# A change to a kernel

A Trainium2 kernel in Tile. Each change is traced through the code before it is run; then its result is given, and at the end why.

## The inputs

The reference program's inputs, by name, type and shape:

~~~text
L0_attn_a_x: float32 [4, 1024, 256]
L0_attn_a_W_q: float32 [256, 256]
L0_attn_a_W_k: float32 [256, 256]
L0_attn_a_W_v: float32 [256, 256]
L0_attn_a_W_o: float32 [256, 256]
L0_attn_a_W_down_kv: float32 [256, 64]
L0_attn_a_W_up_k: float32 [64, 256]
L0_attn_a_W_up_v: float32 [64, 256]
L0_attn_b_Wq: float32 [256, 256]
L0_attn_b_Wv: float32 [256, 256]
L0_attn_b_Wg: float32 [256, 256]
L0_attn_b_Wo: float32 [256, 256]
L0_attn_b_beta: float32 [16]
L0_attn_b_ln_gamma: float32 [256]
L0_attn_b_ln_beta: float32 [256]
L0_ffn_gate_w: float32 [256, 8]
L0_ffn_w1: float32 [8, 256, 1024]
L0_ffn_w2: float32 [8, 1024, 256]
L1_attn_a_qkv_w: float32 [768, 256]
L1_attn_a_out_w: float32 [256, 256]
L1_attn_b_Wi: float32 [256, 256]
L1_attn_b_Wf: float32 [256, 256]
L1_attn_b_Wg: float32 [256, 256]
L1_attn_b_conv_i: float32 [256, 4]
L1_attn_b_conv_f: float32 [256, 4]
L1_attn_b_g_norm_weight: float32 [256]
L1_attn_b_Wo: float32 [256, 256]
L1_ffn_U1: float32 [256, 64]
L1_ffn_V1: float32 [64, 1024]
L1_ffn_b1: float32 [1024]
L1_ffn_U2: float32 [1024, 64]
L1_ffn_V2: float32 [64, 256]
L1_ffn_b2: float32 [256]
~~~

## The kernel

This version passes the check below. Parts that the changes do not touch are left out, as marked.

~~~python
from contextlib import ExitStack
import numpy as np
import concourse.bass as bass
import concourse.tile as tile
from concourse import mybir
from concourse._compat import with_exitstack
F32 = mybir.dt.float32
F32R = mybir.dt.float32r
BF16 = mybir.dt.bfloat16
U32 = mybir.dt.uint32
AF = mybir.ActivationFunctionType
ALU = mybir.AluOpType
AX = mybir.AxisListType
PSUM = bass.MemoryType.PSUM
B, S, D = 4, 1024, 256
NT = B * S
TT = S // 128
H, HD = 16, 16
CH = 512
NE, CAP, HID = 8, 256, 1024
DL = 64
FF, RANK = 1024, 64
LAMBDA = 0.01
EPS = 1e-5
# ... lines 25 to 30 stand in the diff
        nc = self.nc
        self.const = ctx.enter_context(tc.tile_pool(name="const", bufs=1))
        self.dram = ctx.enter_context(tc.tile_pool(name="dram", bufs=2, space=bass.MemoryType.DRAM))
        self.ident = self.const.tile([128, 128], F32, name="ident")
        nc.sync.dma_start(self.ident, t["ident"])
        self.power = self.const.tile([128, TT], F32, name="power")
# ... lines 37 to 42 stand in the diff
                self.to = {
                    (b, c): self.dram.tile([CH, D], F32, name=f"x{b}{c}") for b in range(B) for c in range(2)
                }
            else:
                self.to = self.halves_of(self.out)
            getattr(self, phase)()
            self.res = self.to
    def halves_of(self, x):
        return {(b, c): x[(2 * b + c) * CH : (2 * b + c + 1) * CH, :] for b in range(B) for c in range(2)}
    def pool(self, ctx, name, bufs, **kw):
        return ctx.enter_context(self.tc.tile_pool(name=name, bufs=bufs, reuse_waits="tile", **kw))
    def load(self, pool, name, shape, pattern=None, tag=None, **sizes):
        tl = pool.tile(shape, F32, name=f"{name}_sb", tag=tag or name)
        src = self.t[name]
        if pattern:
            src = src.rearrange(pattern, **sizes)
        self.nc.sync.dma_start(tl, src)
        return tl
    def split(self, pool, src, name):
        nc = self.nc
        hi = pool.tile(list(src.shape), F32R, name=f"{name}_hi")
        lo = pool.tile(list(src.shape), F32R, name=f"{name}_lo")
        nc.vector.tensor_copy(hi, src)
        nc.vector.tensor_tensor(lo, src, hi.bitcast(F32), ALU.subtract)
# ... lines 67 to 84 left out
    def stats(self, work, src):
        nc = self.nc
        n = src.shape[1]
        mv = work.tile([128, n, 2], F32, name="mv")
        for i in range(n):
            st = work.tile([128, 6], F32, name="st", bufs=4)
            nc.vector.bn_stats(st, src[:, i, :])
            nc.vector.bn_aggr(mv[:, i, :], st)
        return mv
    def inv_std(self, work, var, eps):
        nc = self.nc
        n = var.shape[1]
        ve = work.tile([128, TT], F32, name="ve")
        rs = work.tile([128, TT], F32, name="rs")
        nc.vector.tensor_scalar(ve[:, :n], var, eps, None, ALU.add)
        nc.gpsimd.tensor_tensor(rs[:, :n], ve[:, :n], self.power[:, :n], ALU.pow)
        return rs
    def residual(self, b, c, work, name="xr", bufs=None):
        x = work.tile([128, 4, D], F32, name=name, bufs=bufs)
        self.nc.sync.dma_start(x, self.res[b, c].rearrange("(n p) d -> p n d", p=128))
        return x
    def norm_tok(self, b, c, work):
        nc = self.nc
        xs = self.residual(b, c, work, "xi")
# ... lines 109 to 115 stand in the diff
    def flip(self, src, ps):
        for k in range(2):
            pt = ps()
            for i in range(4):
                self.nc.tensor.transpose(
                    pt[:, i * 128 : (i + 1) * 128], src[:, i, k * 128 : (k + 1) * 128], self.ident
                )
            yield k, pt
    def flip_parts(self, src, work, ps):
        nc = self.nc
        xh = work.tile([128, 2, CH], F32R, name="ch", bufs=self.cbufs)
        xl = work.tile([128, 2, CH], F32R, name="cl", bufs=self.cbufs)
        for k, pt in self.flip(src, ps):
            nc.scalar.copy(xh[:, k, :], pt)
            nc.vector.tensor_tensor(xl[:, k, :], pt, xh[:, k, :].bitcast(F32), ALU.subtract)
        return xh, xl
    def norm(self, b, c, work, ps):
        return self.flip_parts(self.norm_tok(b, c, work), work, ps)
    def add_out(self, b, c, work, mm, ps, bias=None):
        nc = self.nc
        xr = self.residual(b, c, work)
        if bias is not None:
            nc.gpsimd.tensor_tensor(xr, xr, bias.unsqueeze(1).to_broadcast([128, 4, D]), ALU.add)
        for i in range(0, 4, 2):
            po = ps()
            for j in range(2):
                mm(po[:, j * D : (j + 1) * D], slice((i + j) * 128, (i + j + 1) * 128))
            xs = xr[:, i : i + 2, :]
            nc.vector.tensor_tensor(xs, xs, po.rearrange("p (j d) -> p j d", j=2), ALU.add)
        nc.sync.dma_start(self.to[b, c].rearrange("(n p) d -> p n d", p=128), xr)
    def weave(self, main, side, share=1.0):
        done = 0
        for i, step in enumerate(main):
            step()
# ... lines 150 to 155 left out
    def spread(self, line, steps, start, end=None):
        for i, step in enumerate(steps):
            at = start if end is None else start + (end - start) * (i + 0.5) / len(steps)
            line.append((at, len(line), step))
    def play(self, line):
        for _, _, step in sorted(line, key=lambda e: e[:2]):
            step()
    def by_rows(self, head, tail):
        for step in head(0):
            step()
        for b in range(B):
            self.weave(tail(b), head(b + 1) if b + 1 < B else [])
    def retention(self):
        nc = self.nc
        with ExitStack() as ctx:
# ... lines 171 to 174 left out
            bank = lambda: pt.tile([128, CH], F32, name="bank")
            self.cbufs = 4
# ... lines 177 to 180 left out
            nc.vector.tensor_scalar(lam, lam, 0.5, 0.5, ALU.mult, ALU.add)
            half = p1.tile([128, 2, 2], F32, name="half")
            nc.vector.tensor_scalar(half, vec[:, :, 1:3], 0.5, None, ALU.mult)
            of = {}
            def recur(b, o):
                st = of[b]["st"] = p2.tile([128, S], F32, name="state")
                pv = self.pair(pp, wv, o, of[b]["x"])
                nc.vector.tensor_tensor_scan(st, lam[:, o : o + 1].to_broadcast([128, S]), pv, 0.0, ALU.mult, ALU.add)
            def read(b, o):
                pq = self.pair(pp, wq, o, of[b]["x"])
                nc.vector.tensor_tensor(of[b]["y"][:, o, :], pq, of[b]["st"], ALU.mult)
            def head(b):
                return self.gated_head(b, of, p2, bank, [recur, read, lambda b, o: self.gate(of[b], o, pp, wg, p2)])
            def scale(b, c):
# ... lines 195 to 197 left out
                for i in range(4):
                    nc.gpsimd.tensor_scalar(
                        yt[:, i, :], yt[:, i, :], mv[:, i, 0:1], rs[:, i : i + 1], ALU.subtract, ALU.mult
# ... lines 201 to 206 left out
        ps = pp.tile([128, 2, CH], F32, name="pj")
# ... lines 208 to 215 left out
    def gated_head(self, b, of, work, bank, parts):
# ... lines 217 to 220 left out
        steps = [start, lambda: normed(0), lambda: normed(1)]
# ... lines 222 to 260 left out
            bank = lambda: pt.tile([128, CH], F32, name="bank")
# ... lines 262 to 315 left out
            bank = lambda: pt.tile([128, CH], F32, name="bank")
# ... lines 317 to 362 left out
    def moe(self):
        nc, tc = self.nc, self.tc
        with ExitStack() as ctx:
# ... lines 366 to 369 left out
            pd = self.dram
            pt = self.pool(ctx, "moe_pt", 7, space=PSUM)
            bank = lambda: pt.tile([128, CH], F32, name="bank")
# ... lines 373 to 379 left out
            for pair in range(B // 2):
                vals = p2.tile([128, TT, 2 * NE, 5], BF16, name="vals")
                nc.vector.tensor_copy(vals[:, :, :, 0:2], place.unsqueeze(2).to_broadcast([128, TT, 2 * NE, 2]))
                rows = [pd.tile([S, D], F32, name=f"rows{i}") for i in range(2)]
# ... lines 384 to 403 left out
    def route(self, pair, m, gate, vals, rows, p1, p2, pt, bank):
        nc = self.nc
        R = 2 * NE
# ... lines 407 to 433 left out
        pr = p2.tile([128, TT, R], F32, name="pr")
# ... lines 435 to 456 left out
            nc.tensor.matmul(pc, lhsT=m["before"], rhs=flat(mask), start=True, stop=False)
# ... lines 458 to 472 left out
        above = compare(ALU.is_gt, least)
# ... lines 474 to 480 left out
        slot = p2.tile(tr, F32, name="slot")
        nc.vector.tensor_tensor(slot, rank(sel), sel, ALU.mult)
        pc = bank()[:, : R * 2 * 5].rearrange("p (r h v) -> p r h v", r=R, h=2)
        for r in range(R):
            hot = p2.tile([128, TT, CAP], BF16, name="hot", tag="hot")
            for t in range(TT):
                nc.vector.tensor_scalar(hot[:, t, :], m["iota"], slot[:, t, r : r + 1], None, ALU.is_equal)
            for h in range(2):
                for t in range(TT):
                    nc.tensor.matmul(
# ... lines 491 to 494 left out
                        stop=t == TT - 1,
# ... lines 496 to 499 left out
        nc.vector.tensor_tensor(idx, lists[:, :, :, 0], lists[:, :, :, 1], ALU.add)
        gates = p2.tile([128, R, 2], F32, name="gates")
        nc.vector.tensor_tensor(gates, lists[:, :, :, 2], lists[:, :, :, 3], ALU.add)
        nc.vector.tensor_tensor(gates, gates, lists[:, :, :, 4], ALU.add)
        return idx, gates
    def expert(self, e, rows, acc, idx, gates, p1, p2, bank):
# ... lines 506 to 508 left out
        for name, k in (("w1", 2), ("w2", NF)):
            parts = [p2.tile([128, k, HID * D // 128 // k], F32R, name=f"{name}{p}") for p in "hl"]
            src = t[name][e].rearrange("(k p) f -> p k f", p=128)
            for q in range(2):
                ks = slice(q * k // 2, (q + 1) * k // 2)
                raw = p2.tile([128, k // 2, HID * D // 128 // k], F32, name="raw", tag="raw")
                nc.sync.dma_start(raw, src[:, ks, :])
                nc.scalar.copy(parts[0][:, ks, :], raw)
                nc.gpsimd.tensor_tensor(parts[1][:, ks, :], raw, parts[0][:, ks, :].bitcast(F32), ALU.subtract)
            w.append(parts)
        w1, w2 = w
        xg = p2.tile([128, 4, D], F32, name="xg")
        for j in range(4):
            nc.gpsimd.indirect_dma_start(
                out=xg[:, j, :],
                out_offset=None,
                in_=rows[j // 2][:, :],
                in_offset=bass.IndirectOffsetOnAxis(ap=idx[:, j // 2 * NE + e, j % 2 : j % 2 + 1], axis=0),
            )
        x = self.flip_parts(xg, p2, bank)
        hh = p2.tile([128, NF, CH], F32R, name="hh", bufs=1)
        hl = p2.tile([128, NF, CH], F32R, name="hl", bufs=1)
        for f in range(NF):
            ps = bank()
            self.project(ps, w1, slice(f * 128, (f + 1) * 128), x)
            h = p2.tile([128, CH], F32, name="h", tag="h", bufs=3)
# ... lines 535 to 537 left out
        for i in range(2):
# ... lines 539 to 552 left out
            for h in range(2):
                y = p2.tile([128, D], F32, name="yg", bufs=4)
                g = gates[:, i * NE + e, h : h + 1]
                nc.scalar.activation(y, ps[:, h * D : (h + 1) * D], AF.Copy, scale=g)
                nc.gpsimd.indirect_dma_start(
# ... lines 558 to 560 left out
                    in_offset=None,
                    compute_op=ALU.add,
                )
    def attention_decay(self):
        nc, tc = self.nc, self.tc
        with ExitStack() as ctx:
            p1 = self.pool(ctx, "at1", 1)
            pd = self.dram
            pm = self.pool(ctx, "at_pm", 2, space=PSUM)
            ps3 = self.pool(ctx, "at_ps", 3, space=PSUM)
            pav = self.pool(ctx, "at_av", 1, space=PSUM)
            pair_ps = lambda: pm.tile([128, 2 * CH], F32, name="mxp")
# ... lines 573 to 579 stand in the diff
                wuv = self.split(p1, self.load(p2, "a_wuv", [128, D], tag="stage"), "wuv")
                wkvd = self.latent_weight(p1, p2, bank)
            fall = self.load(p1, "fall", [128, S])
            grow = self.load(p1, "grow", [128, S])
# ... lines 584 to 594 stand in the diff
                v = p2.tile([128, CH], F32, name="v", tag="v")
                if scale == 1.0:
                    nc.vector.tensor_tensor(v, ps, table[:, at], ALU.mult)
                else:
                    nc.vector.scalar_tensor_tensor(v, ps, scale, table[:, at], ALU.mult, ALU.mult)
                hi = p2.tile([128, CH], F32R, name="vh")
                lo = p2.tile([128, CH], F32R, name="vl")
                nc.scalar.copy(hi, v)
                nc.gpsimd.tensor_tensor(lo, v, hi.bitcast(F32), ALU.subtract)
                for p, src in (("h", hi), ("l", lo)):
                    nc.sync.dma_start(of[b]["d"][name + p][o * 128 : (o + 1) * 128, at], src.bitcast(F32))
            def normed(b, c):
                of[b]["x", c] = self.norm(b, c, p2, bank)
            def queries(b, c, o):
                ps = bank()
                self.project(ps, wq, slice(o * 128, (o + 1) * 128), of[b]["x", c])
                keep(b, "qf", o, c, ps, fall, 1.0 / 16)
                keep(b, "qb", o, c, ps, grow, 1.0 / 16)
            def latent(b, c):
                ps = bank()
                self.project(ps, wkvd, slice(0, 128), of[b]["x", c])
                of[b]["lat", c] = self.stack(ps, p2, "lat")
            def keys(b, c, o):
                ps = bank()
                self.by_stack(ps, [(w[r, o * 128 : (o + 1) * 128], of[b]["lat", c][r, :]) for w, r in self.halves(wuk)])
                keep(b, "kf", o, c, ps, grow, 1.0)
                keep(b, "kb", o, c, ps, fall, 1.0)
            def values(b, c, i):
                ps = bank()
                for j in range(2):
                    ts = slice((2 * i + j) * 128, (2 * i + j + 1) * 128)
# ... lines 626 to 628 left out
                kt = 4 * c + 2 * i
                nc.scalar.copy(self.value_cols(b, kt), ps.rearrange("p (k h d) -> p k h d", k=2, h=H))
            def prepare(b):
                steps = [lambda: start(b)]
                later = []
                for c in range(2):
                    steps.append(lambda c=c: normed(b, c))
                    steps.append(lambda c=c: latent(b, c))
                    for o in range(2):
                        to = steps if o == 0 else later
                        to.append(lambda c=c, o=o: keys(b, c, o))
                        to.append(lambda c=c, o=o: queries(b, c, o))
# ... lines 641 to 658 stand in the diff
                else:
# ... lines 660 to 688 stand in the diff
                if i < 0:
                    self.strips(ps, [(CH, *f, q0)])
                elif i > 3:
# ... lines 692 to 762 stand in the diff
    def value_cols(self, b, kt):
        va = self.va[b % 2][:, kt : kt + 2, : H * 17]
# ... lines 765 to 793 stand in the diff
            if rest and width:
                todo.append((width, lo, *rest))
            lo += width
        for width, lo, w, x, at in sorted(todo, key=lambda a: a[0]):
            if width == 128:
                to = ps[:, min(lo, CH - 256) : min(lo, CH - 256) + 256] if lo + 256 > CH else ps[:, lo : lo + 256]
                rhs = x[:, at : at + 128].unsqueeze(1).to_broadcast([64, 2, 128])
                self.nc.tensor.matmul(to.rearrange("p (a b) -> p a b", a=2), lhsT=w, rhs=rhs, start=True, stop=True)
            else:
                self.nc.tensor.matmul(
                    ps[:, lo : lo + width], lhsT=w, rhs=x[:, at : at + width], start=True, stop=True
                )
    def stack(self, ps, work, name):
        nc = self.nc
        st = work.tile([128, CH], F32R, name=name)
        nc.scalar.copy(st, ps)
        nc.vector.tensor_tensor(st[64:, :], ps[64:, :], st[64:, :].bitcast(F32), ALU.subtract)
        return st
    def halves(self, w):
        return ((w[0], slice(0, 128)), (w[1], slice(0, 64)))
    def by_stack(self, out, parts):
        for n, (w, x) in enumerate(parts):
            self.nc.tensor.matmul(out, lhsT=w, rhs=x, start=n == 0, stop=n == len(parts) - 1)
    def latent_weight(self, p1, p2, bank):
# ... lines 818 to 820 left out
        wv = self.load(p2, "a_wv", [128, 2, D], "(k p) n -> p k n", tag="stage", p=128)
        nc.vector.tensor_tensor(ws, ws, wv, ALU.add)
        ps = bank()
        for o in range(2):
            for k in range(2):
                nc.tensor.matmul(
                    ps[:, o * 128 : (o + 1) * 128],
                    lhsT=ws[:, k, o * 128 : (o + 1) * 128],
                    rhs=wd[:, k, :],
                    start=k == 0,
                    stop=k == 1,
                )
# ... lines 833 to 854 stand in the diff
            p1 = self.pool(ctx, "wn1", 1)
            ps3 = self.pool(ctx, "wn_ps", 3, space=PSUM)
            pt3 = self.pool(ctx, "wn_pt", 3, space=PSUM)
            pav = self.pool(ctx, "wn_av", 2, space=PSUM)
            bank = lambda: ps3.tile([128, CH], F32, name="sc")
            tbank = lambda: pt3.tile([128, CH], F32, name="pt")
            self.cbufs = 2
            with ExitStack() as setup:
                p2 = self.pool(setup, "wn_set", 2)
                raw = self.load(p2, "r_wq", [128, 2, D], "(k p) n -> p k n", tag="stage", p=128)
                nc.vector.tensor_scalar(raw, raw, -(HD**-0.5), None, ALU.mult)
                wq = self.split(p1, raw, "r_wq")
                wk, wv, wo = (self.weight(p1, p2, f"r_{n}", D) for n in ("wk", "wv", "wo"))
            cos = self.load(p1, "cos", [128, S])
            sin = self.load(p1, "sin", [128, S])
# ... lines 870 to 874 left out
            T = [{n: p1.tile([128, 2, S], F32R, name=f"T{n}{i}") for n in "qk"} for i in range(2)]
            va = [p1.tile([128, TT, H * 17 + 15], F32, name=f"va{i}") for i in range(2)]
            vg = [p1.tile([16, H, 32], F32, name=f"vg{i}") for i in range(2)]
            for i in range(2):
                for n in "qk":
                    nc.gpsimd.memset(T[i][n].bitcast(F32), 0.0)
# ... lines 881 to 883 left out
            def start(b):
                of[b] = {
                    "d": {n + p: self.dram.tile([D, S], F32, name=f"r{n}{p}") for n in "qk" for p in "hl"},
                    "on": p2.tile([128, TT, D], F32, name="on"),
                    "sg": p2.tile([128, TT, H, 4], F32, name="sg"),
                    "ng": p2.tile([128, TT, H], F32, name="ng"),
                }
                nc.gpsimd.memset(of[b]["sg"][:, :2], BIG)
            def turned(b, c, o, n, w):
                at = slice(c * CH, (c + 1) * CH)
                ps = bank()
                self.project(ps, w, slice(o * 128, (o + 1) * 128), of[b]["x"])
                v = p2.tile([128, CH], F32, name="v")
                sh = p2.tile([128, CH], F32, name="sh")
                nc.vector.tensor_tensor(v, ps, cos[:, at], ALU.mult)
                nc.vector.stream_shuffle(sh, ps, [i ^ 1 for i in range(32)])
                nc.gpsimd.tensor_tensor(sh, sh, sin[:, at], ALU.mult)
                nc.gpsimd.tensor_tensor(v, v, sh, ALU.add)
                hi = p2.tile([128, CH], F32R, name=f"{n}h", bufs=3)
                lo = p2.tile([128, CH], F32R, name=f"{n}l", bufs=3)
                nc.scalar.copy(hi, v)
                nc.gpsimd.tensor_tensor(lo, v, hi.bitcast(F32), ALU.subtract)
                of[b][n, o] = hi, lo
                for p, src in (("h", hi), ("l", lo)):
                    nc.sync.dma_start(of[b]["d"][n + p][o * 128 : (o + 1) * 128, at], src.bitcast(F32))
                if n == "k" and c == 0:
                    of[b]["kg", o] = kg = [p2.tile([128, H, 4], F32R, name=f"kg{o}{p}") for p in "hl"]
                    for to, src in zip(kg, (hi, lo)):
                        nc.vector.tensor_tensor(
                            to,
                            src[:, :4].bitcast(F32).unsqueeze(1).to_broadcast([128, H, 4]),
                            of_head[:, o, :].unsqueeze(2).to_broadcast([128, H, 4]),
                            ALU.mult,
                        )
            def first_keys(b, c):
# ... lines 919 to 926 left out
                sb = p2.tile([64, CH], F32, name="sgc", bufs=1)
                nc.scalar.copy(sb, ps[:64, :])
                ps = bank()
                for i in range(4):
                    nc.tensor.transpose(ps[:, i * 64 : (i + 1) * 64], sb[:, i * 128 : (i + 1) * 128], self.ident[:64, :64])
                f = 2 if c == 0 else 0
                sg = of[b]["sg"][:, 4 * c : 4 * c + 4]
                nc.scalar.copy(sg[:, f:], ps[:, f * 64 : 256].rearrange("p (t h k) -> p t h k", h=H, k=4))
                nc.vector.tensor_reduce(of[b]["ng"][:, 4 * c : 4 * c + 4, :], sg, AX.X, ALU.min)
            def values(b, c, i):
                ps = bank()
                for j in range(2):
                    self.project_tok(
                        ps[:, j * D : (j + 1) * D], of[b]["x"], slice((2 * i + j) * 128, (2 * i + j + 1) * 128), wv
                    )
                kt = 4 * c + 2 * i
                to = va[b % 2][:, kt : kt + 2, : H * 17].rearrange("p k (h d) -> p k h d", d=17)[:, :, :, :HD]
                nc.scalar.copy(to, ps.rearrange("p (k h d) -> p k h d", k=2, h=H))
# ... lines 945 to 955 left out
            def prepare(b):
                steps = [lambda: start(b)]
                for c in range(2):
                    steps.append(lambda c=c: normed(b, c))
                    for n, w in (("k", wk), ("q", wq)):
                        for o in range(2):
                            steps.append(lambda c=c, o=o, n=n, w=w: turned(b, c, o, n, w))
                    steps.append(lambda c=c: first_keys(b, c))
                    for i in range(2):
                        steps.append(lambda c=c, i=i: values(b, c, i))
                return [*steps, lambda: first_values(b)]
            def fetch(b, g, n):
                for name in "qk":
                    for i, part in enumerate("hhl" if name == "q" else "hlh"):
                        src = of[b]["d"][name + part][64 * g : 64 * g + 64, :].rearrange("(p r) t -> r p t", p=2)
                        nc.sync.dma_start(T[n % 2][name][i:128:4, :, :].bitcast(F32), src)
            def scores(b, g, n, qt):
                k0 = max(qt - 1, 0) * 128
                width = 128 if qt == 0 else 256
                mask = masks[:, 0:1, :] if qt == 0 else masks[:, 1:3, :] if qt == 1 else masks[:, 3:5, :]
                mask = mask.rearrange("p a t -> p (a t)")
                if qt % 4 == 0:
                    of[b, g] = {"nm": p2.tile([128, 4, 4], F32, name="nm")}
                nm = of[b, g]["nm"]
                pr = of[b, g][qt] = p2.tile([128, 4, 256], F32, name="pr", bufs=3)
                for i in range(2):
                    ps = bank()
                    r = slice(64 * i, 64 * i + 64)
                    for p in range(2):
                        nc.tensor.matmul(
                            ps[:, p * 256 : (p + 1) * 256],
                            lhsT=T[n % 2]["q"][r, p, qt * 128 : (qt + 1) * 128],
                            rhs=T[n % 2]["k"][r, p, k0 : k0 + 256],
# ... lines 989 to 991 left out
                    for p in range(2):
                        j = 2 * p + i
                        low = nm[:, qt % 4, j : j + 1]
                        ts = p2.tile([128, 256], F32, name="ts", bufs=4)
                        nc.vector.tensor_tensor_reduce(
                            out=ts[:, :width], in0=ps[:, p * 256 : p * 256 + width], in1=mask, op0=ALU.add, op1=ALU.min,
                            scale=1.0, scalar=of[b]["ng"][:, qt, 4 * g + j : 4 * g + j + 1], accum_out=low,
                        )
                        nc.scalar.activation(pr[:, j, :width], ts[:, :width], AF.Exp, scale=-1.0, bias=low)
            def weigh(b, g, n, qt):
                qc, i = qt // 4, qt % 4
                if i == 0:
                    of[b, g]["av"] = pav.tile([128, CH], F32, name="av")
                av, pr = of[b, g]["av"], of[b, g][qt]
                kts = [0] if qt == 0 else [qt - 1, qt]
                prt = p2.tile([128, 4, 256], F32, name="prt", bufs=3)
                for p in range(2):
                    ps = tbank()
                    for j in range(2):
                        for a in range(len(kts)):
                            nc.tensor.transpose(
                                ps[:, j * 256 + a * 128 : j * 256 + (a + 1) * 128],
                                pr[:, 2 * p + j, a * 128 : (a + 1) * 128],
                                self.ident,
                            )
                    w = 128 * len(kts)
                    src = ps.rearrange("p (j t) -> p j t", j=2)[:, :, :w]
                    to = prt[:, 2 * p : 2 * p + 2, :w]
                    if p == 0:
                        nc.scalar.copy(to, src)
                    else:
                        nc.vector.tensor_copy(to, src)
                for a, kt in enumerate(kts):
                    for j in range(4):
                        h = 4 * g + j
                        nc.tensor.matmul(
                            av[32 * j : 32 * j + 32, i * 128 : (i + 1) * 128],
                            lhsT=va[b % 2][:, kt, 17 * h : 17 * h + 32],
                            rhs=prt[:, j, a * 128 : (a + 1) * 128],
                            start=i == 0 and a == 0,
                            stop=False,
                        )
            def first(b, g, n, qc):
                nm = of[b, g]["nm"]
                t = p2.tile([128, 4, 4, 4], F32, name="tg")
                nc.gpsimd.tensor_tensor(
                    t,
                    of[b]["sg"][:, 4 * qc : 4 * qc + 4, 4 * g : 4 * g + 4, :],
                    nm.unsqueeze(3).to_broadcast([128, 4, 4, 4]),
# ... lines 1041 to 1043 left out
                ps = tbank()
                for i in range(4):
                    nc.tensor.transpose(
                        ps[:16, i * 128 : (i + 1) * 128], t[:, i].rearrange("p j k -> p (j k)"), self.ident
                    )
                pg = p2.tile([16, CH], F32, name="pg", bufs=1)
                nc.scalar.copy(pg, ps[:16, :])
                av = of[b, g]["av"]
                nc.tensor.matmul(
                    av,
                    lhsT=vg[b % 2][:, 4 * g : 4 * g + 4, :].rearrange("p h d -> p (h d)"),
                    rhs=pg,
# ... lines 1056 to 1062 stand in the diff
                    for i in range(5):
                        if i < 4:
                            steps.append(lambda qt=4 * qc + i: scores(b, g, n, qt))
                        if i > 0:
                            steps.append(lambda qt=4 * qc + i - 1: weigh(b, g, n, qt))
                    steps.append(lambda qc=qc: first(b, g, n, qc))
                return steps
            def finish(b):
                for c in range(2):
                    z = self.flip_parts(of[b]["on"][:, 4 * c : 4 * c + 4, :], p2, bank)
                    self.add_out(b, c, p2, lambda po, at: self.project_tok(po, z, at, wo), bank)
            groups = [(b, g) for b in range(B) for g in range(4)]
            for step in prepare(0):
                step()
            for n in range(2):
                fetch(*groups[n], n)
            prep = []
            for n, (b, g) in enumerate(groups):
                if g == 0 and b + 1 < B:
                    prep = prepare(b + 1)
                take = -(-len(prep) // max(3 - g, 1))
                now, prep = prep[:take], prep[take:]
                self.weave(attend(b, g, n), now)
                if n + 2 < len(groups):
                    fetch(*groups[n + 2], n + 2)
                if g == 3:
                    finish(b)
# ... lines 1090 to 1093 left out
def _constants():
    c = {}
    i = np.arange(128)
    c["ident"] = np.eye(128)
# ... lines 1098 to 1100 left out
    c["place"] = np.stack(np.broadcast_arrays(i[:, None], 128 * np.arange(TT)[None, :]), 2)
    t = np.arange(S) - S // 2
    c["grow"], c["fall"] = (np.broadcast_to(np.exp(s * LAMBDA * t), (128, S)) for s in (1, -1))
    off = i[:, None] - i[None, :]
    c["diag"] = np.exp(-2 * LAMBDA * np.stack([np.maximum(off, 0), np.maximum(-off, 0)], 1))
    inv = (1.0 / ROPE_BASE ** (np.arange(0, HD, 2, dtype=np.float32) / np.float32(HD))).astype(np.float32)
    freqs = np.outer(np.arange(S, dtype=np.float32), inv)
    emb = np.concatenate([freqs, freqs], -1).astype(np.float64).T
    c["cos"] = np.tile(np.cos(emb), (8, 1))
    c["sin"] = np.tile(np.sin(emb) * np.where(np.arange(HD) % 2 == 0, -1.0, 1.0)[:, None], (8, 1))
    own, before, first = i[None, :] <= i[:, None], i[None, :] >= i[:, None], i[None, :] < N_GLOBAL
    c["masks"] = np.where(np.stack([own, before | first, own, before, own], 1), 0.0, BIG)
    h = np.arange(H)
    c["of_head"] = i[:, None, None] // HD + 8 * np.arange(2)[None, :, None] == h[None, None, :]
# ... lines 1115 to 1117 left out
    return {k: np.ascontiguousarray(v, dtype=np.float32) for k, v in c.items()}
def _layout(i):
# ... lines 1120 to 1122 left out
    o["a_wk"], o["a_wv"] = i[a + "W_k"].T, i[a + "W_v"].T
# ... lines 1124 to 1126 left out
    for k in ("q", "v", "g", "o"):
        o["b_w" + k] = i[b + "W" + k].T
    o["b_vec"] = np.stack([np.repeat(i[b + "beta"], HD), i[b + "ln_gamma"], i[b + "ln_beta"]], 1)
    for n, w in zip("qkv", i[r + "qkv_w"].reshape(3, D, D)):
        o["r_w" + n] = w.T
    o["r_wo"] = i[r + "out_w"].T
# ... lines 1133 to 1137 left out
    o["b1"] = i[lr + "b1"].reshape(FF // 128, 128).T
    o["b2"] = i[lr + "b2"].reshape(1, D)
    return o
def kernel(**inputs):
# ... lines 1142 to 1146 left out
    for name, v in {**_layout({k: np.asarray(v) for k, v in inputs.items()}), **_constants()}.items():
# ... lines 1148 to 1155 left out
~~~

## The check

Each version is built for the chip and then run in the instruction-level simulator with its race detector on. The run must end, and the outputs must be finite and agree with the reference within bounds. A version can fail by a data race, a semaphore race, a deadlock, NaN or inf, wrong values, a read of memory that it has not written, or a refusal by the build. The simulator fills memory that was never written with NaN and refuses most reads of bytes that still belong to an earlier tile. Tile gives a tile its slot at its first write; tiles of one tag take their slots in the order in which the code first writes them, while other ready work may be reordered; a deadlock over slots is found when the kernel is built.

## Change 1, to the kernel above

~~~diff
--- before.py
+++ after.py
@@ -25,6 +25,7 @@
 N_GLOBAL = 4
 ROPE_BASE = 10000.0
 BIG = 1e30
+LEAD = 1.4
 class Model:
     def __init__(self, ctx, tc, t, out):
         self.tc, self.nc, self.t, self.out = tc, tc.nc, t, out
@@ -37,6 +38,7 @@
         nc.gpsimd.memset(self.power, -0.5)
         self.res = self.halves_of(t["x"])
         self.cbufs = 2
+        self.scaler = nc.gpsimd
     def run(self, phases):
         for i, phase in enumerate(phases):
             if i + 1 < len(phases):
@@ -109,7 +111,7 @@
         mv = self.stats(work, xs)
         rs = self.inv_std(work, mv[:, :, 1], EPS)
         for i in range(4):
-            nc.vector.tensor_scalar(
+            self.scaler.tensor_scalar(
                 xs[:, i, :], xs[:, i, :], mv[:, i, 0:1], rs[:, i : i + 1], ALU.subtract, ALU.mult
             )
         return xs
@@ -573,7 +575,7 @@
             bank = lambda: ps3.tile([128, CH], F32, name="sc")
             with ExitStack() as setup:
                 p2 = self.pool(setup, "at_set", 2)
-                self.groups(p1, p2, pd)
+                self.groups(p1, p2)
                 wq = self.weight(p1, p2, "a_wq", D)
                 wo = self.weight(p1, p2, "a_wo", D)
                 wuk = self.split(p1, self.load(p2, "a_wuk", [128, D], tag="stage"), "wuk")
@@ -584,11 +586,10 @@
             diag = self.load(p1, "diag", [128, 2, 128])
             p2 = self.pool(ctx, "at2", 2)
             of = {}
-            self.cbufs = 2
+            self.cbufs = 1
             def start(b):
                 of[b] = {
                     "d": {n + p: pd.tile([D, S], F32, name=f"d{n}{p}") for n in ("qf", "qb", "kf", "kb") for p in "hl"},
-                    "on": p1.tile([128, TT, D], F32, name="on"),
                 }
             def keep(b, name, o, c, ps, table, scale):
                 at = slice(c * CH, (c + 1) * CH)
@@ -641,18 +642,18 @@
                     for i in range(2):
                         later.append(lambda c=c, i=i: values(b, c, i))
                 return steps, later
-            def fetch(b, g, n):
-                self.fetch(g, n, of[b]["d"], ("qf", "qb", "kf", "kb"))
-            def maximum(b, g, n, qt, j):
-                T = self.T[n % 2]
-                r, p, qs = slice(64 * (j % 2), 64 * (j % 2) + 64), j // 2, slice(qt * 128, (qt + 1) * 128)
+            def fetch(m):
+                self.fetch(m, of[m // 8]["d"], ("qf", "qb", "kf", "kb"))
+            def maximum(m, qc, i, j):
+                T = self.T[m % 4]
+                qt = 4 * qc + i
+                r, qs = slice(64 * j, 64 * j + 64), slice(qt * 128, (qt + 1) * 128)
                 if j == 0:
-                    of[b, g, qt] = p2.tile([128, 4, 128], F32, name="dgs", bufs=12)
-                f = (T["qf"][r, p, qs], T["kf"][r, p, :])
-                k = (T["qb"][r, p, qs], T["kb"][r, p, :])
+                    of["dg", m, qt] = p2.tile([128, 2, 128], F32, name="dgs", bufs=14)
+                f = (T["qf"][r, qs], T["kf"][r, :])
+                k = (T["qb"][r, qs], T["kb"][r, :])
                 ps = pair_ps()
-                i = qt % 4
-                if qt < 4:
+                if qc == 0:
                     self.strips(ps[:, :CH], [((4 - i) * 128, *k, qt * 128), (i * 128, *f, 0)])
                     self.strips(ps[:, CH:], [(CH, *k, CH)])
                     dg, rest = ps[:, :128], ps[:, 128:]
@@ -660,29 +661,29 @@
                     self.strips(ps[:, :CH], [(CH, *f, 0)])
                     self.strips(ps[:, CH:], [((3 - i) * 128, *k, (qt + 1) * 128), ((i + 1) * 128, *f, CH)])
                     dg, rest = ps[:, -128:], ps[:, :-128]
-                mp = of[b, g]["mp"]
+                mp = of["mp", m, qc]
                 nc.vector.tensor_tensor_reduce(
-                    out=of[b, g, qt][:, j, :], in0=dg, in1=diag[:, qt // 4, :], op0=ALU.mult, op1=ALU.max,
+                    out=of["dg", m, qt][:, j, :], in0=dg, in1=diag[:, qc, :], op0=ALU.mult, op1=ALU.max,
                     scale=1.0, scalar=-BIG, accum_out=mp[:, j, i, 0:1],
                 )
                 nc.vector.tensor_reduce(mp[:, j, i, 1:2], rest, AX.X, ALU.max)
-            def shift(b, g, n, qc):
-                nm = p2.tile([128, 4, 4], F32, name="nm")
-                nc.vector.tensor_reduce(nm, of[b, g]["mp"], AX.X, ALU.max, negate=True)
-                self.max_rows(nm, n, qc, p2, bank, ("qf", "qb"))
+            def shift(m, qc):
+                nm = p2.tile([128, 2, 4], F32, name="nm")
+                nc.vector.tensor_reduce(nm, of["mp", m, qc], AX.X, ALU.max, negate=True)
+                self.max_rows(nm, m, qc, p2, bank, ("qf", "qb"))
                 for i in range(4):
-                    dg = of[b, g, 4 * qc + i]
-                    nc.gpsimd.tensor_tensor(dg, dg, nm[:, :, i].unsqueeze(2).to_broadcast([128, 4, 128]), ALU.add)
-            def maxima(b, g, n, qc):
+                    dg = of["dg", m, 4 * qc + i]
+                    nc.gpsimd.tensor_tensor(dg, dg, nm[:, :, i].unsqueeze(2).to_broadcast([128, 2, 128]), ALU.add)
+            def maxima(m, qc):
                 def start():
-                    of[b, g] = {"mp": p2.tile([128, 4, 4, 2], F32, name="mp")}
-                steps = [lambda i=i, j=j: maximum(b, g, n, 4 * qc + i, j) for i in range(4) for j in range(4)]
-                return [start, *steps, lambda: shift(b, g, n, qc)]
-            def score(b, g, n, qc, kt, j):
-                T = self.T[n % 2]
-                r, p, ks = slice(64 * (j % 2), 64 * (j % 2) + 64), j // 2, slice(kt * 128, (kt + 1) * 128)
-                f = (T["kf"][r, p, ks], T["qf"][r, p, :])
-                k = (T["kb"][r, p, ks], T["qb"][r, p, :])
+                    of["mp", m, qc] = p2.tile([128, 2, 4, 2], F32, name="mp")
+                steps = [lambda i=i, j=j: maximum(m, qc, i, j) for i in range(4) for j in range(2)]
+                return [start, *steps, lambda: shift(m, qc)]
+            def score(m, qc, kt, j):
+                T = self.T[m % 4]
+                r, ks = slice(64 * j, 64 * j + 64), slice(kt * 128, (kt + 1) * 128)
+                f = (T["kf"][r, ks], T["qf"][r, :])
+                k = (T["kb"][r, ks], T["qb"][r, :])
                 q0 = qc * CH
                 ps = bank()
                 i = kt - 4 * qc
@@ -692,71 +693,78 @@
                     self.strips(ps, [(CH, *k, q0)])
                 else:
                     self.strips(ps, [(i * 128, *k, q0), (128,), ((3 - i) * 128, *f, q0 + (i + 1) * 128)])
-                    nc.tensor.transpose(ps[:, i * 128 : (i + 1) * 128], of[b, g, kt][:, j, :], self.ident)
+                    nc.tensor.transpose(ps[:, i * 128 : (i + 1) * 128], of["dg", m, kt][:, j, :], self.ident)
                 pr = p2.tile([128, CH], F32, name="pr", bufs=8)
                 nc.scalar.activation(pr, ps, AF.Exp)
                 return pr
-            def attend(b, g, n, qc):
-                order = [*range(4 * qc, 4 * qc + 4), *(kt for kt in range(TT) if kt // 4 != qc)]
+            def attend(t):
+                pairs = [(m, qc) for m, qc in ((t - 1, 1), (t, 0)) if 0 <= m < 8 * B]
+                order = {
+                    qc: [*range(4 * qc, 4 * qc + 4), *(kt for kt in range(TT) if kt // 4 != qc)] for qc in range(2)
+                }
                 waiting = []
                 st = {}
-                def weigh(kt, prs):
-                    if kt == order[0]:
+                def weigh(s, prs):
+                    if s == 0:
                         st["av"] = pav.tile([128, CH], F32, name="av")
-                    for j in range(4):
+                    for (m, qc, j), pr in prs:
+                        r = 64 * (m % 2) + 32 * j
                         nc.tensor.matmul(
-                            st["av"][32 * j : 32 * j + 32, :],
-                            lhsT=self.value_lhs(b, kt, 4 * g + j),
-                            rhs=prs[j],
-                            start=kt == order[0],
-                            stop=kt == order[-1],
+                            st["av"][r : r + 32, :],
+                            lhsT=self.value_lhs(m // 8, order[qc][s], 2 * (m % 8) + j),
+                            rhs=pr,
+                            start=s == 0,
+                            stop=s == TT - 1,
                         )
-                    if kt == order[-1]:
-                        self.divide(st["av"], of[b]["on"][:, 4 * qc : 4 * qc + 4, 64 * g : 64 * g + 64], p2, bank)
-                def step(kt):
-                    waiting.append((kt, [score(b, g, n, qc, kt, j) for j in range(4)]))
+                    if s == TT - 1:
+                        to = {}
+                        for m, qc in pairs:
+                            b = m // 8
+                            if (b, qc) not in of:
+                                of[b, qc] = p2.tile([128, 4, D], F32, name="on", bufs=3)
+                            to[m % 2] = of[b, qc][:, :, 32 * (m % 8) : 32 * (m % 8) + 32]
+                        self.divide(st["av"], to, p2, bank)
+                def step(s):
+                    prs = [((m, qc, j), score(m, qc, order[qc][s], j)) for j in range(2) for m, qc in pairs]
+                    waiting.append((s, prs))
                     if len(waiting) > 1:
                         weigh(*waiting.pop(0))
-                return [*(lambda kt=kt: step(kt) for kt in order), lambda: weigh(*waiting.pop(0))]
+                return [*(lambda s=s: step(s) for s in range(TT)), lambda: weigh(*waiting.pop(0))]
             def finish(b, c):
-                z = self.flip_parts(of[b]["on"][:, 4 * c : 4 * c + 4, :], p2, bank)
+                z = self.flip_parts(of[b, c], p2, bank)
                 self.add_out(b, c, p2, lambda po, at: self.project_tok(po, z, at, wo), bank)
             line = []
-            for n in range(4 * B):
-                b, g = n // 4, n % 4
-                if g == 0:
-                    first, later = prepare(b)
-                    if b == 0:
-                        self.spread(line, first, -5, -4)
-                        self.spread(line, later, -2.5, -0.5)
-                    else:
-                        self.spread(line, first, 8 * b - 8, 8 * b - 4)
-                        self.spread(line, later, 8 * b - 4, 8 * b - 0.5)
-                self.spread(line, [lambda b=b, g=g, n=n: fetch(b, g, n)], max(2 * n - 2, n - 4))
+            for b in range(B):
+                first, later = prepare(b)
+                if b == 0:
+                    self.spread(line, first, -5, -4)
+                    self.spread(line, later, -1.5, -0.1)
+                else:
+                    self.spread(line, first, 8 * b - 8, 8 * b - 4)
+                    self.spread(line, later, 8 * b - 4, 8 * b - 0.5)
+                for c in range(2):
+                    self.spread(line, [lambda b=b, c=c: finish(b, c)], 8 * b + 8.4 + c)
+            for m in range(8 * B):
+                self.spread(line, [lambda m=m: fetch(m)], max(m - 2, 0.1 * m - 3.5))
                 for qc in range(2):
-                    u = 2 * n + qc
-                    self.spread(line, maxima(b, g, n, qc), u - 1.5, u - 0.5)
-                    self.spread(line, attend(b, g, n, qc), u, u + 1)
-                if g == 3:
-                    self.spread(line, [lambda b=b, c=c: finish(b, c) for c in range(2)], 8 * b + 8.2, 8 * b + 8.8)
+                    self.spread(line, maxima(m, qc), m + qc - LEAD, m + qc - LEAD + 1)
+            for t in range(8 * B + 1):
+                self.spread(line, attend(t), t, t + 1)
             self.play(line)
-    def groups(self, p1, setup, pd):
-        nc = self.nc
-        self.T = [
-            {n: p1.tile([128, 2, S], F32R, name=f"T{n}{i}") for n in ("qf", "qb", "kf", "kb")} for i in range(2)
-        ]
+    def groups(self, p1, setup):
+        nc = self.nc
+        self.T = [{n: p1.tile([128, S], F32R, name=f"T{n}{i}") for n in ("qf", "qb", "kf", "kb")} for i in range(4)]
         ones4 = setup.tile([4, S], F32, name="ones4", bufs=1)
-        zeros4 = setup.tile([4, 2 * S], F32, name="zeros4", bufs=1)
+        zeros4 = setup.tile([4, S], F32, name="zeros4", bufs=1)
         nc.vector.memset(ones4, 1.0)
         nc.vector.memset(zeros4, 0.0)
-        self.zeros = pd.tile([4, 2, S], F32, name="zeros", bufs=1)
-        nc.sync.dma_start(self.zeros, zeros4.rearrange("p (a t) -> p a t", a=2))
+        self.zeros = self.dram.tile([4, S], F32, name="zeros", bufs=1)
+        nc.sync.dma_start(self.zeros, zeros4)
         for T in self.T:
-            for n, tl in T.items():
-                nc.gpsimd.memset(tl.bitcast(F32), 0.0)
+            for i, (n, tl) in enumerate(T.items()):
+                (nc.gpsimd if i % 2 else nc.vector).memset(tl.bitcast(F32), 0.0)
                 if n[0] == "k":
-                    for p in range(2):
-                        nc.sync.dma_start(tl[3:128:32, p, :].bitcast(F32), ones4)
+                    nc.sync.dma_start(tl[3:128:32, :].bitcast(F32), ones4)
         self.va = [p1.tile([128, TT, H * 17 + 15], F32, name=f"va{i}") for i in range(2)]
         for va in self.va:
             nc.gpsimd.memset(va, 1.0)
@@ -765,29 +773,29 @@
         return va.rearrange("p k (h d) -> p k h d", d=17)[:, :, :, :HD]
     def value_lhs(self, b, kt, h):
         return self.va[b % 2][:, kt, 17 * h : 17 * h + 32]
-    def fetch(self, g, n, d, names):
-        nc = self.nc
+    def fetch(self, m, d, names):
+        nc = self.nc
+        ch = 32 * (m % 8)
         for name in names:
-            tl = self.T[n % 2][name]
+            tl = self.T[m % 4][name]
             if name[0] == "q":
-                nc.sync.dma_start(tl[3:128:32, :, :].bitcast(F32), self.zeros)
+                nc.sync.dma_start(tl[3:128:32, :].bitcast(F32), self.zeros)
             for i, part in enumerate("hhl" if name[0] == "q" else "hlh"):
-                src = d[name + part][64 * g : 64 * g + 64, :].rearrange("(p r) t -> r p t", p=2)
-                nc.sync.dma_start(tl[i:128:4, :, :].bitcast(F32), src)
-    def max_rows(self, nm, n, qc, work, bank, names):
-        nc = self.nc
-        both = work.tile([128, 4, 2, 4], F32R, name="both")
+                nc.sync.dma_start(tl[i:128:4, :].bitcast(F32), d[name + part][ch : ch + 32, :])
+    def max_rows(self, nm, m, qc, work, bank, names):
+        nc = self.nc
+        both = work.tile([128, 2, 2, 4], F32R, name="both")
         nc.vector.tensor_copy(both[:, :, 0, :], nm)
         nc.vector.tensor_tensor(both[:, :, 1, :], nm, both[:, :, 0, :].bitcast(F32), ALU.subtract)
         ps = bank()
-        nc.tensor.transpose(ps[:32, :128], both.bitcast(F32).rearrange("p j h q -> p (j h q)"), self.ident)
-        rows = work.tile([32, 128], F32R, name="rows")
-        nc.scalar.copy(rows, ps[:32, :128])
-        dr = self.dram.tile([32, 128], F32, name="dr")
+        nc.tensor.transpose(ps[:16, :128], both.bitcast(F32).rearrange("p j h q -> p (j h q)"), self.ident)
+        rows = work.tile([16, 128], F32R, name="rows")
+        nc.scalar.copy(rows, ps[:16, :128])
+        dr = self.dram.tile([16, 128], F32, name="dr", bufs=4)
         nc.sync.dma_start(dr, rows.bitcast(F32))
-        src = dr.rearrange("(p x q) t -> x p (q t)", p=2, x=4)
+        src = dr.rearrange("(x q) t -> x (q t)", x=4)
         for name in names:
-            nc.sync.dma_start(self.T[n % 2][name][3:128:32, :, qc * CH : (qc + 1) * CH].bitcast(F32), src)
+            nc.sync.dma_start(self.T[m % 4][name][3:128:32, qc * CH : (qc + 1) * CH].bitcast(F32), src)
     def strips(self, ps, parts):
         lo, todo = 0, []
         for width, *rest in parts:
@@ -833,22 +841,25 @@
         w = p2.tile([128, 2, 128], F32, name="wkvd")
         nc.scalar.copy(w, ps[:, :256].rearrange("p (k n) -> p k n", k=2))
         return self.split(p1, w, "wkvd")
-    def divide(self, av, on, work, bank):
-        nc = self.nc
+    def divide(self, av, to, work, bank):
+        nc = self.nc
+        n = 64 * max(to) + 64
         osb = work.tile([128, CH], F32, name="osb", tag="v")
-        nc.scalar.copy(osb, av)
+        nc.scalar.copy(osb[:n], av[:n])
         ps = bank()
         for i in range(4):
-            nc.tensor.transpose(ps[:, i * 128 : (i + 1) * 128], osb[:, i * 128 : (i + 1) * 128], self.ident)
+            nc.tensor.transpose(ps[:, i * 128 : i * 128 + n], osb[:n, i * 128 : (i + 1) * 128], self.ident[:n, :n])
         p4 = ps.rearrange("p (i j d) -> p i j d", i=4, j=4)
-        rc = work.tile([128, 4, 4], F32, name="rc")
-        nc.vector.reciprocal(rc, p4[:, :, :, HD])
-        nc.vector.tensor_tensor(
-            on.rearrange("p i (j d) -> p i j d", j=4),
-            p4[:, :, :, :HD],
-            rc.unsqueeze(3).to_broadcast([128, 4, 4, HD]),
-            ALU.mult,
-        )
+        for x, on in to.items():
+            rc = work.tile([128, 4, 2], F32, name="rc")
+            js = slice(2 * x, 2 * x + 2)
+            nc.vector.reciprocal(rc, p4[:, :, js, HD])
+            nc.vector.tensor_tensor(
+                on.rearrange("p i (j d) -> p i j d", j=2),
+                p4[:, :, js, :HD],
+                rc.unsqueeze(3).to_broadcast([128, 4, 2, HD]),
+                ALU.mult,
+            )
     def attention_window(self):
         nc = self.nc
         with ExitStack() as ctx:
@@ -1056,7 +1067,8 @@
                     start=False,
                     stop=True,
                 )
-                self.divide(av, of[b]["on"][:, 4 * qc : 4 * qc + 4, 64 * g : 64 * g + 64], p2, tbank)
+                to = {x: of[b]["on"][:, 4 * qc : 4 * qc + 4, 64 * g + 32 * x : 64 * g + 32 * x + 32] for x in range(2)}
+                self.divide(av, to, p2, tbank)
             def attend(b, g, n):
                 steps = []
                 for qc in range(2):
~~~

### Trace

1. Hunks in order.
- `LEAD = 1.4` is a new number for the timeline.
- `self.scaler = nc.gpsimd` moves the four `tensor_scalar` calls of `norm_tok` to GpSimd.
- `groups(p1, p2)` loses `pd`.
- `self.cbufs` goes from 2 to 1 in `attention_decay` (tags `ch`, `cl` of pool `at2`). `on` leaves `p1`.
- `fetch`, `maximum`, `shift`, `maxima`, `score` now handle one head pair `m` (0..31). Tables are `T[m % 4]`, `dgs` is [128,2,128] with 14 slots, and `mp`, `nm` are halved.
- `attend(t)` joins (t-1, qc 1) and (t, qc 0) in one `av` bank. `on` becomes [128,4,D] with 3 slots.
- The timeline is rewritten, with t from 0 to 32.
- `groups`, `fetch`, `max_rows` use [128,S] tables, a [4,S] zeros tile and a [16,128] `dr` with `bufs=4`.
- `divide` takes a dictionary `to` and `n = 64 * max(to) + 64`. The window phase passes keys 0 and 1.

2. `norm_tok` on GpSimd. The operands are `xs`, `mv`, `rs`, all SBUF tiles of `work`, so the ban on GpSimd touching PSUM is not met. `retention` prints the same instruction form, `nc.gpsimd.tensor_scalar(yt..., mv[:, i, 0:1], rs[:, i : i + 1], ...)`. `rs` comes from a GpSimd `pow` on the same partitions, and Tile tracks the read after write. Nothing fails here.

3. Table layout. `tl[i:128:4, :]` is 32 partitions, and the source is `ch : ch + 32` with `ch = 32 * (m % 8)`. Channel c sits at partitions 4c to 4c+2, so head j holds 64j to 64j+63, as `r` says. Row 3 of each 32 takes zeros for q and `ones4` for k, both [4,S]. In `max_rows`, `both` flattens to 16 rows (j h q). `(x q) t -> x (q t)` with x=4 gives x = 2j+h, partition 3+32x: head 0 gets 3 and 35, head 1 gets 67 and 99. The layout agrees with `r`.

4. Is a table refilled too early? `fetch(m)` stands at m-2, since 0.1m-3.5 is never larger for m >= 0. The last reader of the slot's earlier content is `attend(m-3)`, for (m-4, qc 1), whose steps end before m-2. The reads are written first, and Tile orders the rest. For m=0 the fetch at -2 needs channels 0..31, produced by `o == 0` in `first` at -5..-4. For m=4 the fetch at 2 needs `o == 1`, written by -0.1. These hold.

5. `dgs` slots. Each unit writes eight tiles. Those for unit u+1 start at u-0.25, u-0.05, u+0.15, u+0.35, two each. Those for unit u are last read at u+0.055, 0.167, 0.278, 0.389, two each. The live count goes 8, 10, 12, 10, 12, 10, 8, 10, 8. The peak of 12 is under 14. `pr`: four per step, two steps alive, eight in all, which is `bufs=8`.

6. `cbufs = 1`: do two of these tiles have to live together? `flip_parts` does `xh = work.tile([128, 2, CH], F32R, name="ch", bufs=self.cbufs)`, and `normed` stores the result in `of[b]["x", c]`. `prepare(0)` appends for c=0: `normed(0)`, `latent(0)`, `keys(0, o=0)`, `queries(0, o=0)` to `steps`. By `to = steps if o == 0 else later`, `keys(0, o=1)` and `queries(0, o=1)` go to `later`. Then c=1: `normed(1)` goes to `steps`. `spread` puts `first` at -5..-4 and `later` at -1.5..-0.1, so the written order is normed(0), ..., normed(1), latent(1), ..., queries(0, o=1).

`queries` passes `of[b]["x", c]` to `project`, so the c=0 `ch` tile has a reader after the c=1 `ch` tile's first write. With one slot, `nc.scalar.copy(xh[:, k, :], pt)` of normed(1) waits for a release that needs queries(0, o=1).

7. Could the scheduler hoist queries(0, o=1) to break this? It takes `ps = bank()`, tag `sc`, the tag that latent(1) uses before it. Tiles of one tag are first written in code order, so queries(0, o=1) cannot write its bank until latent(1) has written its own. latent(1) projects `of[b]["x", 1]`, which waits on the `ch` slot. The cycle is: copy of normed(1) waits for queries(0, o=1), which waits for latent(1), which waits for that copy. The flip banks of normed(1) also stay unreleased. In the previous version two slots held both c. The body of `project` is not printed, but x is its only activation operand. The cycle closes at b=0, before any attention step.

8. `on` with three slots. (0,0) is written from t=0, (0,1) from t=1, (1,0) from 8.94, (1,1) from 9.94. `finish(0,0)` is at 8.4 and `finish(0,1)` at 9.4. At most three are alive, and each finish follows its last divide (7.94 and 8.94). No trouble.

9. `attend` at the ends. A middle t writes quadrants `64 * (m % 2) + 32 * j` for both parities, all four, each with its own `start`. The `first_mm` clear covers only the quadrants written, per the PSUM page of the Trainium skill, so the groups do not disturb each other. At t=0 only m=0 exists: n=64, and rows 0..63 were written. At t=32 only (31, 1) exists: m % 2 = 1, `to` has key 1 alone, n=128. `nc.scalar.copy(osb[:n], av[:n])` then reads partitions 0..63, which no matmul wrote in this `av` tile. With one `pav` slot they still hold t=31's data, which the simulator refuses. This is a second fault, met only in a run.

10. `divide` in the window phase: keys 0 and 1 give n=128, and `first` writes all of `av` through a [.., 128] lhsT. Each x takes 32 columns of `on`, viewed as j=2 by 16. This is consistent.

11. Weighing. Two faults stand. The single `ch`/`cl` slot against the deferred `queries(0, o=1)` is a slot cycle on every legal schedule, and it is found while the kernel is built. The stale half-bank at t=32 would come only at the end of the phase in a run. The forecast is a deadlock over slots at build, with the stale read ranked second.

Verdict before the run: it deadlocks (chance of passing: 3 in 100).

### Result

The version deadlocked.

~~~text
DeadlockException: Deadlock detected!
Tile ch_311 (needed by I-318, InstTensorCopy from kernel.py::131) is waiting for a slot of tag 'ch' (without tag= or offset=, a tile's tag is its name) of pool 'at2' (bufs=1); all of that tag's slots are held by ch_220.
Tile xi_3920 (needed by I-3921, InstDMACopy from kernel.py::106) is waiting for a slot of tag 'xi' (without tag= or offset=, a tile's tag is its name) of pool 'at2' (bufs=2); all of that tag's slots are held by xi_1491, xi_814.
Tile xr_6980 (needed by I-6981, InstDMACopy from kernel.py::106) is waiting for a slot of tag 'xr' (without tag= or offset=, a tile's tag is its name) of pool 'at2' (bufs=2); all of that tag's slots are held by xr_3802, xr_4247.
If the tiles on a line above must be live at the same time, raise bufs= for their tag or give some of them another tag.
  line 1164, in kernel: with _tile.TileContext(nc) as tc:
~~~

## Trying a fix

Steps 6 and 7 found this: `ch_311` is body 0's second half, and `ch_220` holds the only slot (`bufs=1`) for the deferred reader; the `xi` and `xr` lines follow from it. Two slots cure it. Step 9's stale half of `av` needs `divide` to begin at its lowest key.

~~~diff
--- before.py
+++ after.py
@@ -587,5 +587,5 @@
             p2 = self.pool(ctx, "at2", 2)
             of = {}
-            self.cbufs = 1
+            self.cbufs = 2
             def start(b):
                 of[b] = {
@@ -844,10 +844,12 @@
     def divide(self, av, to, work, bank):
         nc = self.nc
-        n = 64 * max(to) + 64
+        lo, n = 64 * min(to), 64 * max(to) + 64
         osb = work.tile([128, CH], F32, name="osb", tag="v")
-        nc.scalar.copy(osb[:n], av[:n])
+        nc.scalar.copy(osb[lo:n], av[lo:n])
         ps = bank()
         for i in range(4):
-            nc.tensor.transpose(ps[:, i * 128 : i * 128 + n], osb[:n, i * 128 : (i + 1) * 128], self.ident[:n, :n])
+            nc.tensor.transpose(
+                ps[:, i * 128 + lo : i * 128 + n], osb[lo:n, i * 128 : (i + 1) * 128], self.ident[lo:n, lo:n]
+            )
         p4 = ps.rearrange("p (i j d) -> p i j d", i=4, j=4)
         for x, on in to.items():
~~~

Both halves of body 0 now fit, and for later bodies each `finish` releases its slot before `normed(b, 1)`. The second slot takes 8 KiB per partition, as it did in the earlier version; against that version `dgs` saves 10 and `on` adds 4, so the total stays below the earlier version's. At t=32 only rows 64 to 127 are copied and transposed, and only their columns are read. The remaining risk is another slot cycle in the new timeline; success is likely. Chance of passing: 85 in 100.

The patched version passed the check.

The build ends and the whole phase runs, with both edits in place, though not on a chip. Neither edit was tested alone, so the need for the one in `divide` rests on reading. The patch cures the slot cycle and gives up one line of the change, the cut of `cbufs` to one. By reading, moving the `o == 1` queries ahead of `normed(1)` would not be enough with one slot: `finish(0, 1)` at 9.4 needs a `ch` tile between `normed(2, 0)` and `queries(2, 0, 0)`, so a similar cycle closes there. That `xi` and `xr` merely follow is likely.

## Why change 1 failed

The deciding rule is that a tag has as many slots as its `bufs`, and that its tiles are first written in code order; the order comes from the check's text, and the slot count from the message's `bufs=1`. Before the change, `self.cbufs = 2` gave both halves of a batch a slot, so the deferred reader held up nothing.

For `divide` the rule is the check's refusal to read bytes that still belong to an earlier tile. Before the change every `av` tile held four heads of one group, one per quadrant, so a copy of the whole tile read only what that tile's matmuls had written.

On a chip. The build stops while the instructions are being ordered, so no program exists and nothing reaches a chip.

The trace in hindsight. Steps 6 and 7 decided it: the deferred reader, then the `sc` order that prevents hoisting. One step is false. Step 8 says "(0,0) is written from t=0, (0,1) from t=1"; `divide` runs in the ninth of nine steps, so the first writes stand at 0.94 and 1.94. Step 7 took `project` reading `x` from left-out lines.

The failing run settles the cycle only. Step 9's second fault, rows 0..63 read at t=32 though that tile never wrote them, was never reached with the old `divide`. The patched version reads rows 64..127 there, because `lo` is `64 * min(to)`.

To carry over. When a tag's `bufs` is lowered, list every reader of each tile in the order the timeline writes the steps, deferred lists included, and check whether a reader falls after the first write of that tag that needs the tile's slot and must itself wait for that write, for instance through data, through another tag's order or through both.
